# A change to a kernel

A Trainium2 kernel in raw Bass. Each change is traced through the code before it is run; then its result is given, and at the end why.

## The inputs

The reference program's inputs, by name, type and shape:

~~~text
x: float32 [3125, 128]
src: int32 [100000]
dst: int32 [100000]
edge_type_200: int32 [100000]
edge_weight1: float32 [100000, 1]
L0_gnn_V1: float32 [8, 128, 128]
L0_gnn_comp1: float32 [200, 8]
L0_gnn_loop1: float32 [128, 128]
L0_gnn_bias1: float32 [128]
L0_gnn_V2: float32 [8, 128, 128]
L0_gnn_comp2: float32 [200, 8]
L0_gnn_loop2: float32 [128, 128]
L0_gnn_bias2: float32 [128]
L1_gnn_W1: float32 [128, 128]
L1_gnn_b1: float32 [128]
L1_gnn_W2: float32 [128, 128]
L1_gnn_b2: float32 [128]
~~~

## The kernel

This version passes the check below. Parts that the changes do not touch are left out, as marked.

~~~python
from contextlib import ExitStack
import concourse.bass as bass
import numpy as np
from concourse import mybir
ALU = mybir.AluOpType
ACT = mybir.ActivationFunctionType
AX = mybir.AxisListType
F32, F16, BF16, I32, U8 = mybir.dt.float32, mybir.dt.float16, mybir.dt.bfloat16, mybir.dt.int32, mybir.dt.uint8
P = 128
N, D, E, R, NB = 3125, 128, 100000, 200, 8
GROUPS = -(-N // P)
LAST_ROWS = N - (GROUPS - 1) * P
TILES = 784
GATHERED = -(-E // P)
RAW = 7
XG = 5
QUAD = 4
QUADS = -(-GROUPS // QUAD)
PASS = 7
PASSES = 3
LAST_BLOCKS = GROUPS - PASSES * PASS
FIRST_EARLY = 10
STATIC = FIRST_EARLY + QUADS - 1
UNIT_AT = {(STATIC + i, 2): QUADS - 1 + i for i in range(6)}
UNIT_AT.update({at: QUADS + 5 + i for i, at in enumerate(((22, 1), (22, 2), (22, 3), (23, 0), (23, 1), (23, 2), (23, 3), (24, 0), (24, 1)))})
UNITS = PASSES * QUADS
# ... lines 27 to 33 stand in the diff
CHUNKS = TILES // CHUNK
CPG = 4
NODES = P // CPG
SRC_BLOCKS = GROUPS
TW = 7
MAX_AT = NODES - 1
CN = MAX_AT + TW
MARGIN = CN + 2
ZW = MARGIN + P + CN + 1
KEYS = SRC_BLOCKS * TW
HALF = CHUNK // 2
HALVES = CHUNKS * 2
HALF_MAX_AT = 13
HN = HALF_MAX_AT + TW
PE_ROW = CHUNK + 2
HALF_ROW = HALF + 1
PICK_HALVES = ((0, 13), (13, 12))
PICK_SIXTHS = (((0, 5), (5, 9), (9, 13)), ((13, 17), (17, 21), (21, 25)))
PICKED = 22 * CPG
SOURCES = 4
SPLIT_GROUPS = 5
FIRST_PICK, END_PICK = CPG + 1, CHUNKS - 2
COEF_RING = 8
ET = 8
ET_CHUNKS = TILES // ET
RH = R // 2
TYPE_ROWS, TYPE_COLS = 125, E // 125
PAD_DST = 4000
EPS = 1e-5
def after(eng, sem, value):
    if isinstance(value, int) and value <= 0:
        return
    eng.wait_ge(sem, value)
def quad_slabs(q):
    return min(QUAD, GROUPS - q * QUAD) if isinstance(q, int) else QUAD
def is_group(g, number):
    return isinstance(g, int) and g == number
class Chain:
    def __init__(self, eng, sem, base=0):
        self.eng, self.sem, self.at, self.count = eng, sem, base, 0
    def link(self, ins):
        self.at, self.count = self.at + 1, self.count + 1
        ins.then_inc(self.sem, 1)
        self.eng.wait_ge(self.sem, self.at)
def semaphore(nc, t, ctx, name):
    if t.second_branch and t.numbers:
        return ctx.enter_context(nc.semaphore(name, num=t.numbers.pop()))
    made = ctx.enter_context(nc.semaphore(name))
    if t.first_branch:
        t.numbers.append(made.num)
    return made
def flat(ap):
    return ap.rearrange("p a b -> p (a b)")
def one(ap, g):
    if isinstance(g, int):
        return ap[:, g, :]
    return ap[:, bass.ds(g, 1), :].rearrange("p a b -> p (a b)")
def prepare(nc, io, t):
    x, src, dst, norm = io["x"], io["src"], io["dst"], io["edge_weight1"]
    with ExitStack() as ctx:
        sb = lambda n, s, d: ctx.enter_context(nc.sbuf_tensor("pre_" + n, s, d))
        sem = lambda n: ctx.enter_context(nc.semaphore("pre_" + n))
        raw_src, raw_dst = sb("raw_src", [P, RAW, P], I32), sb("raw_dst", [P, RAW, P], I32)
        raw_norm = sb("raw_norm", [P, RAW, P], F32)
        src_f, dst_f = sb("src_f", [P, RAW, P], F32), sb("dst_f", [P, RAW, P], F32)
        stats, mv = sb("stats", [P, GROUPS, 6], F32), sb("mv", [P, GROUPS, 2], F32)
        rstd, shift = sb("rstd", [P, GROUPS], F32), sb("shift", [P, GROUPS], F32)
        t_max, t_min = sb("t_max", [P, RAW], F32), sb("t_min", [P, RAW], F32)
        diag = [sb(f"diag{i}", [P, RAW, P], F32) for i in range(2)]
        lowest, highest = sb("lowest", [P, TILES], F32), sb("highest", [1, TILES], F32)
        n0, start = sb("window_lo", [P, TILES], F32), sb("chunk_lo", [P, CHUNKS + 2], F32)
        half_lo, half_copy = sb("half_lo", [P, HALVES + 4], F32), sb("half_copy", [1, CHUNKS + 2, 2, 2], F32)
        at_f, edge_f, copy_f = sb("at_f", [1, TILES], F32), sb("edge_f", [1, CHUNKS], F32), sb("copy_f", [1, CHUNKS + 2, 2], F32)
        half_at, half_edge = sb("half_at", [1, CHUNKS, HALF], F32), sb("half_edge", [1, CHUNKS], F32)
        copy_base, nodes32 = sb("copy_base", [1, GROUPS, CPG, 2], F32), sb("nodes32", [1, GROUPS, CPG], F32)
        wrong, bad = sb("wrong", [1, 2 * TILES + 9 * CHUNKS], F32), sb("bad", [1, 1], F32)
        ia, fa = sb("ia", [P, TILES], I32), sb("fa", [P, TILES], F32)
        comp = sb("comp", [RH, 2, 2 * NB], F32)
        rest = sb("rest", [RH, 2, 2 * NB], F32)
        raw_type, type_byte = sb("raw_type", [TYPE_ROWS, TYPE_COLS], I32), sb("type_byte", [TYPE_ROWS, TYPE_COLS], U8)
# ... lines 114 to 189 left out
        def _(pool):
# ... lines 191 to 225 left out
            for i in range(FIRST_TILES):
# ... lines 227 to 414 left out
    def __init__(self, nc, t, ctx, name, layer, whole=True):
        self.nc, self.t, self.layer, self.in_chunks = nc, t, layer, not whole
# ... lines 417 to 534 left out
def relational_layer(nc, io, t, layer, rows_in, rows_out):
    name = f"rel{layer}"
    with ExitStack() as ctx:
# ... lines 538 to 588 left out
                body(g, g % 2)
            ends = (FIRST_EARLY, STATIC) if layer else (GROUPS - 3,)
            for begin, end in zip((4,) + ends, ends):
                loop[0] = begin
                with eng.Fori(begin // 2, end // 2) as pair:
                    for parity in range(2):
                        body(pair * 2 + parity, parity)
            for g in range(ends[-1], GROUPS):
                body(g, g % 2)
        def chunks_of(g):
            return CHUNKS - (GROUPS - 1) * CPG if is_group(g, GROUPS - 1) else CPG
        def makes(g, j):
            return layer == 0 and not (isinstance(g, int) and g * CPG + j + AHEAD >= ET_CHUNKS)
        loop = [0]
        def unit_of(g, j):
            if layer == 0:
                return None
            if isinstance(g, int):
                return UNIT_AT.get((g, j))
            return g - FIRST_EARLY if loop[0] == FIRST_EARLY and j == 2 else None
        def blocks_of(u):
            first = u // QUADS * PASS if isinstance(u, int) else 0
            return first, first + PASS
        def bank(b, n):
            return b[:, 0:n * CN].rearrange("p (a n) -> p a n", n=CN)
        def half_bank(b):
            return b[:, 0:SRC_BLOCKS * HN].rearrange("p (a n) -> p a n", n=HN)
        def first_picks(c):
            return isinstance(c, int) and FIRST_PICK <= c < END_PICK and c % 2 == 1
        def number(g, j):
            return 2 * g - 2 + j // 2
        def gathers(s, late=False):
            return CHUNK if late else CHUNK - (1 if layer == 1 else s % 2)
        def landings(half, s, late=False):
            if layer == 1 and late:
                return PICKED // 2 * (gathers(s) * 16) + (half - PICKED // 2) * (CHUNK * 16)
            if layer == 0 and s % 2 == 1:
                return half * (CHUNK * 16) if isinstance(half, int) and half < 3 else half * (gathers(s) * 16) + 2 * 16
            return half * (gathers(s) * 16)
        @block.gpsimd
        def _(pool):
            g_ = nc.gpsimd
            def stage(which, c):
                n = (2, 2, 4)[which] * CHUNK
                g_.tensor_copy(idx[which][:, :], t.idx[:, bass.ds(c * CHUNK, n)]).then_inc(idx_ready, 1)
            def half_way(c):
                if layer == 0:
                    hold(pool, co.product_done, c)
                else:
                    hold(pool, picked, 2 * c - 10 if not (isinstance(c, int) and 2 * c - 10 > 2 * PICKED) else 2 * PICKED)
            def chunk(m, s, is_end=False, late=False):
                c = m * SLOTS_RING + s
                hold(pool, edges_done, c - (SLOTS_RING - 1))
                landed = (ring_even, ring_odd)[s % 2]
                hold(pool, landed, landings(m * (SLOTS_RING // 2) + s // 2, s, late))
                if s in (0, 2, 4):
                    hold(pool, idx_ready, m * 3 + (s // 2 - 2))
                if not is_end and s in (0, 2, 6):
                    stage({0: 1, 2: 2, 6: 0}[s], c + 2)
                which, start = (s // 2, s % 2) if s < 4 else (2, s - 4)
                for i in range(gathers(s, late)):
                    if isinstance(c, int) and c * CHUNK + i >= GATHERED:
                        break
                    if i == HALF:
                        half_way(c)
                    n = start * CHUNK + i
                    g_.indirect_dma_start(ring[:, s * CHUNK + i, :], None, rows_in,
                                          bass.IndirectOffsetOnAxis(ap=idx[which][:, n:n + 1], axis=0)).then_inc(landed, 16)
            def ahead_of(c, h):
                if layer == 0:
                    begun = {(5, 0): 1, (5, 1): 3, (6, 0): 5, (6, 1): 6, (7, 0): 7, (7, 1): 8}
                    hold(pool, co.product_done, begun.get((c, h), 0))
                elif c == 3:
                    hold(pool, split_done, 4 + h)
                elif c >= 4 and h == 1:
                    hold(pool, picked, 2 * c - 4)
                elif c >= 4:
                    hold(pool, picked if c == 4 else edges_done, 2 if c == 4 else c - 4)
            for c in range(FIRST_TILES // CHUNK if layer == 0 else 0, SLOTS_RING):
                landed = (ring_even, ring_odd)[c % 2]
# ... lines 669 to 675 stand in the diff
                      .then_inc(landed, 16)
            rounds = CHUNKS // SLOTS_RING
            with pool.Fori(1, PICKED // SLOTS_RING if layer else rounds) as m:
                for s in range(SLOTS_RING):
                    chunk(m, s)
            if layer == 1:
                for s in range(SLOTS_RING):
                    chunk(PICKED // SLOTS_RING, s, late=True)
            for s in range(CHUNKS % SLOTS_RING):
                chunk(rounds, s, is_end=True, late=layer == 1)
        if layer == 0:
            @block.sync
            def _(sp):
                for m in range(AHEAD):
                    co.load(sp, m, m % 4)
                def load_sources(g, j):
                    k, s = number(g + 1, j), j // 2
                    after(sp, pick_ready, 2 * k - 2)
                    rows = io["src"].rearrange("(a n) -> a n", a=1)
                    sp.dma_start(src_row[s][:, :], rows[:, bass.ds((g * CPG + (CPG + j)) * (CHUNK * P) + (CHUNK - 1) * P, P)].to_broadcast([P, P]))\
                      .then_inc(src_in[s], 16)
                def store_slab(q, parity):
                    sp.dma_start(t.A_dram[bass.ds(q, 1), :, :].rearrange("a p (b n) -> (a p) b n", n=P),
                                 A[parity][:, :, MARGIN:MARGIN + P]).then_inc(a_out, 16)
                def group(g, parity):
                    for j in range(chunks_of(g)):
                        if makes(g, j):
                            co.load(sp, g * CPG + (j + AHEAD), (j + AHEAD) % 4)
                        if j % 2 == 1 and not (isinstance(g, int) and not first_picks((g + 1) * CPG + j)):
                            load_sources(g, j)
                        if j == 1 and not is_group(g, 0):
                            sp.wait_ge(a_kept, (g * CPG + 1) * 2)
                            store_slab(g - 1, 1 - parity)
                groups(sp, group)
                sp.wait_ge(a_kept, HALVES)
                store_slab(GROUPS - 1, (GROUPS - 1) % 2)
                sp.wait_ge(a_out, 16 * GROUPS)
        else:
            @block.sync
            def _(sp):
                def load_sources(k, s):
                    after(sp, pick_ready, 2 * (k - (SOURCES - 1)))
                    rows = io["src"].rearrange("(a n) -> a n", a=1)
                    sp.dma_start(src_row[s][:, :], rows[:, bass.ds(k * (CHUNK * P) + (CHUNK - 1) * P, P)].to_broadcast([P, P]))\
                      .then_inc(src_in[s], 16)
                def load_early(u, s):
                    b0, b1 = blocks_of(u)
                    q = u % QUADS if isinstance(u, int) else u
                    n = quad_slabs(q)
                    sp.wait_ge(early_done, u - 1 + EARLY_BIAS)
                    sp.dma_start(t.early_slots[s][:, 0:n, :, :].rearrange("p n b d -> p n (b d)"),
                                 t.A_dram[bass.ds(q * QUAD, n), :, b0 * P:b1 * P].rearrange("n p d -> p n d")).then_inc(early_in[s], 16)
                    if b0 == 0:
                        sp.wait_ge(early_kept, u + EARLY_BIAS)
                        sp.dma_start(root_row[:, 0:n * P], t.root_dram[bass.ds(q * QUAD, n), :].rearrange("(a n) d -> a (n d)", a=1).to_broadcast([P, n * P]))\
                          .then_inc(row_in, 16)
                def group(g, parity):
                    for j in range(chunks_of(g)):
                        c = g * CPG + j
                        if not (isinstance(c, int) and c + (SOURCES - 1) >= PICKED):
                            load_sources(c + (SOURCES - 1), (j + SOURCES - 1) % SOURCES)
                        own = unit_of(g, 2) if j == 0 else None
                        if own is not None and not (isinstance(own, int) and own > 2 * QUADS - 3):
                            load_early(own, parity)
                        here = unit_of(g, j)
                        if isinstance(here, int) and 2 * QUADS - 4 < here < UNITS - 1:
                            load_early(here + 1, (here + 1) % 2)
                for k in range(SOURCES - 1):
                    load_sources(k, k)
                sp.wait_ge(roots_kept, 1)
                sp.dma_start(t.root_dram[:, :], roots_t).then_inc(roots_out, 16)
                sp.wait_ge(roots_out, 16)
                groups(sp, group)
                for q in range(2):
                    sp.wait_ge(early_done, UNITS - 1 + q + EARLY_BIAS)
                    s = (UNITS + q) % 2
                    sp.dma_start(t.early_slots[s][:, :, 0:LAST_BLOCKS, :].rearrange("p n b d -> p n (b d)"),
                                 t.A_dram[q * QUAD:(q + 1) * QUAD, :, PASSES * PASS * P:].rearrange("n p d -> p n d")).then_inc(t.last_in[q], 16)
        @block.vector
        def _(dve):
# ... lines 756 to 903 left out
        def _(pe):
# ... lines 905 to 950 left out
            def sum_edges(g, c, j, at):
# ... lines 952 to 956 left out
                pe.wait_ge((ring_even, ring_odd)[s], landings(g * (CPG // 2) + (j // 2 + 1), j, late) - 16 * max(0, gathers(j, late) - n))
# ... lines 958 to 1350 left out
        self.layer = 1 if last else 0
# ... lines 1352 to 1722 left out
~~~

## The check

Each version is built for the chip and then run in the instruction-level simulator with its race detector on. The run must end, and the outputs must be finite and agree with the reference within bounds. A version can fail by a data race, a semaphore race, a deadlock, NaN or inf, wrong values, a read of memory that it has not written, or a refusal by the build. The simulator fills memory that was never written with NaN and refuses most reads of bytes that still belong to an earlier tile.

## Change 1, to the kernel above

~~~diff
--- before.py
+++ after.py
@@ -27,7 +27,7 @@
 EARLY_BIAS = 2
 SLOTS = 5
 CARRIED_SLABS, FIRST_CARRIED, CARRIED_BLOCKS = 2, 16, 24
-FIRST_TILES = 32
+FIRST_TILES = 16
 CHUNK = 8
 SLOTS_RING = 8
 RING = SLOTS_RING * CHUNK
@@ -669,7 +669,7 @@
                 hold(pool, landed, landings(c // 2, c))
                 if c == SLOTS_RING - 2:
                     stage(0, SLOTS_RING)
-                for i in range(c * CHUNK, c * CHUNK + gathers(c)):
+                for i in range(c * CHUNK, c * CHUNK + (CHUNK if layer == 0 and c < 4 else gathers(c))):
                     if i % HALF == 0:
                         ahead_of(c, i // HALF % 2)
                     g_.indirect_dma_start(ring[:, i, :], None, rows_in, bass.IndirectOffsetOnAxis(ap=t.idx[:, i:i + 1], axis=0))\
~~~

### Trace

1. The diff, hunk by hunk.
 - Hunk 1: `FIRST_TILES` 32 → 16. It sets the trip count of `for i in range(FIRST_TILES)` in `prepare` and the start of `range(FIRST_TILES // CHUNK if layer == 0 else 0, SLOTS_RING)`. It touches the gathers into `ring`, the reads of `t.idx`, and `ring_even` and `ring_odd`.
 - Hunk 2: the count of gathers in a prologue chunk becomes `CHUNK if layer == 0 and c < 4 else gathers(c)`. It touches the same ring, and the total on `ring_odd`.

2. Coverage of ring tiles in layer 0. Before, `prepare` covers tiles 0..31 and the prologue covers c=4..7. After, `prepare` covers 0..15 (chunks 0 and 1) and the prologue runs c=2..7. c=2 issues i=16..23, c=3 issues i=24..31 (8, not 7), c=4 issues 32..39, c=5 issues 40..46, c=6 issues 48..55, c=7 issues 56..62. The same 62 tiles are gathered, so no ring tile is lost or written twice. The eighth tile of chunk 3 needs a gather because `FIRST_PICK` is 5: `first_picks` leaves out c=3. The new conditional supplies it.

3. Do the totals on `ring_odd` still match `landings`? Layer 0, s odd: half 0, 1, 2 give 0, 128, 256; half 3 gives 3*112+32 = 368. Increments: chunk 1 adds 128, chunk 3 adds 128 (256), chunk 5 adds 112 (368), chunk 7 adds 112 (480). The loop's first odd chunk c=9 holds for m*4+0 = 4 halves with m symbolic: 4*112+32 = 480. The counts agree. Had chunk 3 issued 7, every later wait would be 16 too high; hunk 2 prevents that.

4. `ring_even`: chunks 0, 2, 4, 6 add 128 each. c=8 holds for 4*128 = 512, which is met exactly. A late round keeps the same arithmetic: m=12, s=3 has half 49, so 49*112+32 = 5520 = 256 + 47*112.

5. Can the new holds block for ever? c=2 holds `ring_even` at landings(1,2) = 128, supplied by chunk 0. c=3 holds `ring_odd` at landings(1,3) = 128, supplied by chunk 1. Both chunks are issued in `prepare` and depend on nothing later. `ahead_of(2, h)` and `ahead_of(3, h)` take `begun.get(..., 0)`, value 0. `hold` is among the omitted lines, but a bound of 0 on `product_done` is met at the start. The waits for (5,0)..(7,1) are unchanged. No cycle appears.

6. Does the consumer see data that has now perhaps not landed? PE waits `landings(g * (CPG // 2) + (j // 2 + 1), j, late) - 16 * max(0, gathers(j, late) - n)`. For g=0, j=2: half 2, 256 in full; with n=4 it is 192, chunk 0 plus four gathers. For g=0, j=3: 256 in full; with n=4 it is 256-16*3 = 208 = 128+80, five gathers where four are needed. With n=8 the max is 0 and 256 is asked. The bound is never too low, though `gathers(3)` says 7 while 8 are issued: the base 256 counts all eight.

7. Could such a wait be met by different increments? The Trainium skill warns that two DMAs in flight on one semaphore can fill each other's count, so a partial value does not prove which bytes landed. Between chunks, the new prologue holds for chunk 0 before chunk 2 and chunk 1 before chunk 3, so 128 is complete before the next parity chunk starts. Inside a chunk, a partial count, if `n` could be 4, would share one semaphore among eight gathers. That hazard would be one of the scheme and not of the edit: with n=4, even chunks such as c=4 would already use 64 over a base with eight gathers. For chunk 3 the margin would be one gather larger. How the detector treats gathers on one Pool queue is not printed. The edit adds no weaker kind of wait, but the moved chunks now may be in flight while PE waits, so a small risk stays open.

8. Operands of the moved gathers: `t.idx[:, i:i+1]` for i=16..31. The prologue already reads `t.idx` columns 32..46 and 48..62 in the same place, so the table outlives `prepare`; columns 16..31 were read inside `prepare` before. The writes of `t.idx` are omitted. The destination `ring[:, i, :]` and `rows_in` are those of c=4..7. Chunks 2 and 3 are first occupants of their slots, so no earlier reader has to be waited for; chunk c=10 still holds `edges_done` at 3.

9. The index staging: `if c == SLOTS_RING - 2` still fires once, at c=6, so the `idx_ready` counts are unchanged.

10. Layer 1: its range starts at 0 and the conditional needs `layer == 0`, so it issues `gathers(c)` = 7 as before and `landings` is unchanged.

11. Weighing: no certain fault was found. The riskiest new access is PE's read of chunk 3's ring tiles while Pool may still be gathering them; the quoted `pe.wait_ge` with 256 covers it, and hunk 2 keeps the 256 reachable. The residue is a partial-count semaphore race or a hidden use of `FIRST_TILES`. The forecast is a pass.

Verdict before the run: it passes the check (chance of passing: 83 in 100).

### Result

The version passed the check. It also gave the right result on a Trainium2 chip.

## Why change 1 passed

A near version deadlocked:

~~~text
DeadlockException: Deadlock detected!
simulate(): machine quiescent with 6 timeline(s) still parked — deadlock:
  Core 0: PL waits for an instruction of its own.
  The program has branches, so an instruction said to be still to come may never run.
  Core 0: PL is stuck at I-575 (EventSemaphore, just before kernel.py:675): ring_odd (Sem101) is 240 and must be >= 256. PL I-580 (DMACopy, kernel.py:675) would add 16, but comes 3 instructions after this wait, on the same engine; 47 more instructions would add to it.
[cut]
~~~

From that version to this one:

~~~diff
--- before.py
+++ after.py
@@ -670,5 +670,5 @@
                 if c == SLOTS_RING - 2:
                     stage(0, SLOTS_RING)
-                for i in range(c * CHUNK, c * CHUNK + gathers(c)):
+                for i in range(c * CHUNK, c * CHUNK + (CHUNK if layer == 0 and c < 4 else gathers(c))):
                     if i % HALF == 0:
                         ahead_of(c, i // HALF % 2)
~~~

In layer 0 the prologue now starts at chunk 2, because `FIRST_TILES` is 16 and the range starts at `FIRST_TILES // CHUNK`. Chunk 3 is therefore gathered by a loop whose length was `gathers(c)`, and `gathers(3)` is 7. But `landings` counts eight gathers per odd chunk while `half < 3`, so it asks `ring_odd` for 256 before chunk 5.

With seven gathers, chunks 1 and 3 give 128 + 112 = 240. That is the message: `ring_odd` is 240 and must be at least 256. PL is stuck at I-575, and I-580, which would add 16, comes later on the same engine, so nothing can raise the count. The passing line `(CHUNK if layer == 0 and c < 4 else gathers(c))` gives chunk 3 its eighth gather, and 128 + 128 = 256. After chunks 5 and 7 the total is 480, which is what chunk 9 asks.

In the original kernel chunk 3 lay below `FIRST_TILES` of 32, outside this loop, which is what protected the shorter count there. The deciding rule comes from the code: the increments of the chunks that a wait counts must add up to the value it asks for, which before chunk 5 is what `landings` promises. The message confirms it.

The trace in hindsight. The forecast was right. Step 3 decided it: it added up `ring_odd`, found 480 against 480, and said that seven gathers in chunk 3 would leave later waits 16 too high, which is the near version's 240 against 256.

Step 4 is false in "m=12, s=3 has half 49". `CHUNKS` is 98, so the tail runs only s=0 and s=1 at m=12. The last odd chunk is 97, with half 48 and 48*112+32 = 5408.

Steps 2, 5 and 8 rested on left-out lines: the body of the gather loop in `prepare`, `hold`, and the writes of `t.idx`. The partial-count doubt of step 7 drew no report in the simulator. The chip gave the right result, which does not prove such waits safe.

To carry over. When chunks move from one issuing loop to another that chooses its own number of gathers, add up the semaphore increments chunk by chunk against the function that computes the waits, up to the first wait after the moved chunks.
